# A change to a kernel

A Trainium2 kernel in Tile for eight cores. Each change is traced through the code before it is run; then its result is given, and at the end why.

## The inputs

From the reference program:

~~~python
kernel_name = 'mk_seq_postln_d1_jaxref_r4_a9acad'
~~~

The reference program's inputs, by name, type and shape, before any split over the cores:

~~~text
L0_attn_x: bfloat16 [4, 1024, 256]
L0_attn_W_qkv: bfloat16 [768, 256]
L0_attn_W_out: bfloat16 [256, 256]
L0_ffn_shared_w1: bfloat16 [1024, 256]
L0_ffn_shared_b1: bfloat16 [1024]
L0_ffn_shared_w2: bfloat16 [256, 1024]
L0_ffn_shared_b2: bfloat16 [256]
L0_ffn_router_w: bfloat16 [8, 256]
L0_ffn_router_b: bfloat16 [8]
L0_ffn_spec_w1: bfloat16 [8, 1024, 256]
L0_ffn_spec_b1: bfloat16 [8, 1024]
L0_ffn_spec_w2: bfloat16 [8, 256, 1024]
L0_ffn_spec_b2: bfloat16 [8, 256]
~~~

## The kernel

This version passes the check below.

~~~python
import numpy as np
import ml_dtypes
import concourse.tile as tile
import concourse.bass as bass
from concourse import mybir
BF = mybir.dt.bfloat16
F16 = mybir.dt.float16
F32 = mybir.dt.float32
I32 = mybir.dt.int32
U32 = mybir.dt.uint32
AF = mybir.ActivationFunctionType
ALU = mybir.AluOpType
AX = mybir.AxisListType
ET = mybir.EngineType
PSUM = bass.MemoryType.PSUM
NT = 4
NE = 8
LN_EPS = 1e-5
def input_shard_spec():
    return {"L0_attn_x": (("core_a", "core_b"), None, None)}
def _tables():
    p = np.arange(128)
    ident = np.eye(128)
    tri = (p[:, None] < p[None, :]).astype(np.float64)
    head = (p[:, None] // 16 == p[None, :] // 16).astype(np.float64)
    head8 = (p[:, None] // 16 == np.arange(8)[None, :]).astype(np.float64)
    ex = np.zeros((128, 2, 128))
    for j in range(2):
        for h in range(8):
            ex[8 * j + h, j, 16 * h:16 * h + 16] = -1.0
    cb = np.concatenate([ident, tri, head, head8, ex.reshape(128, 256)], 1)
    cb = cb.astype(ml_dtypes.bfloat16)
    io8 = np.tile(np.arange(8)[None], (128, 8))
    tm = np.tile(np.repeat(128.0 * (np.arange(8) % 4), 8)[None], (128, 1))
    cf = np.concatenate([io8, tm, p[:, None], np.ones((128, 8)), np.full((128, 1), -0.5),
                         np.full((128, 4), np.e)], 1).astype(np.float32)
    mb = np.zeros((2, 128, 1), np.float32)
    mb[0] = -3e38
    return cb, cf, mb
def kernel(tc, ins, outs):
    nc = tc.nc
    x = ins["L0_attn_x"][0]
    wqkv = ins["L0_attn_W_qkv"]
    wout = ins["L0_attn_W_out"]
    sw1, sb1 = ins["L0_ffn_shared_w1"], ins["L0_ffn_shared_b1"]
    sw2, sb2 = ins["L0_ffn_shared_w2"], ins["L0_ffn_shared_b2"]
    rw, rb = ins["L0_ffn_router_w"], ins["L0_ffn_router_b"]
    ew1, eb1 = ins["L0_ffn_spec_w1"], ins["L0_ffn_spec_b1"]
    ew2, eb2 = ins["L0_ffn_spec_w2"], ins["L0_ffn_spec_b2"]
    out = outs[0].rearrange("b (h t p) d -> (b h) t p d", h=2, p=128)
    tcb, tcf, tmb = _tables()
    dcb, dcf, dmb = (nc.inline_tensor(a, name=n) for a, n in ((tcb, "tcb"), (tcf, "tcf"), (tmb, "tmb")))
    from contextlib import ExitStack
    with ExitStack() as st:
        cst = st.enter_context(tc.tile_pool(name="cst", bufs=1))
        wrk = st.enter_context(tc.tile_pool(name="wrk", bufs=4))
        pmm = st.enter_context(tc.tile_pool(name="pmm", bufs=3, space=PSUM))
        pxg = st.enter_context(tc.tile_pool(name="pxg", bufs=1, space=PSUM))
        pyp = st.enter_context(tc.tile_pool(name="pyp", bufs=2, space=PSUM))
        pac = st.enter_context(tc.tile_pool(name="pac", bufs=1, space=PSUM))
        def mm(shape, dt=F32):
            return pmm.tile(shape, dt, tag="mm", name="mm")
        def yp(shape, dt=F32):
            return pyp.tile(shape, dt, tag="yp", name="yp")
        wqkvT = cst.tile([128, 2, 768], BF, name="wqkvT")
        xT = cst.tile([128, 2, 1024], BF, name="xT")
        woT = cst.tile([128, 2, 272], BF, name="woT")
        mb = cst.tile([128, 1], F32, name="mb")
        cb = cst.tile([128, tcb.shape[1]], BF, name="cb")
        cf = cst.tile([128, tcf.shape[1]], F32, name="cf")
        won = cst.tile([128, 2, 256], BF, name="won")
        rwn = cst.tile([8, 256], BF, name="rwn")
        b1n = cst.tile([72, 128], BF, name="b1n")
        b2n = cst.tile([9, 256], BF, name="b2n")
        rbb = cst.tile([128, 8], BF, name="rbb")
        nc.sync.dma_start_transpose(out=xT[:], in_=x[:, :])
        nc.sync.dma_start_transpose(out=wqkvT[:], in_=wqkv[:, :])
        nc.sync.dma_start_transpose(out=woT[:, :, 0:256], in_=wout[:, :])
        nc.scalar.dma_start(out=cb[:], in_=dcb[:, :])
        nc.scalar.dma_start(out=rwn[:], in_=rw[:, :])
        nc.scalar.dma_start(out=won[:], in_=wout[:, :].rearrange("(k p) f -> p k f", p=128))
        nc.scalar.dma_start(out=cf[:], in_=dcf[:, :])
        nc.scalar.dma_start(out=rbb[:], in_=rb[:].partition_broadcast(128))
        nc.scalar.dma_start(out=b1n[0:64], in_=eb1[:, :].rearrange("e (c p) -> (e c) p", p=128))
        nc.scalar.dma_start(out=b1n[64:72], in_=sb1[:].rearrange("(c p) -> c p", p=128))
        nc.scalar.dma_start(out=b2n[0:8], in_=eb2[:, :])
        nc.scalar.dma_start(out=b2n[8:9], in_=sb2[:].rearrange("(o f) -> o f", o=1))
        hp_ = nc.gpsimd.partition_id() % 2
        nc.gpsimd.dma_start(out=mb[:], in_=dmb[bass.ds(hp_, 1)].rearrange("o p f -> (o p) f"))
        hf = nc.tensor.partition_id() % 2
        own = [bass.ds(hf * 512 + t * 128, 128) for t in range(NT)]
        ownall = bass.ds(hf * 512, 512)
        w1 = [cst.tile([128, 2, 1024], BF, name=f"w1_{e}") for e in range(NE + 1)]
        w2 = [cst.tile([128, 8, 256], BF, name=f"w2_{e}") for e in range(NE + 1)]
        nc.sync.dma_start_transpose(out=w1[NE][:], in_=sw1[:, :])
        nc.sync.dma_start_transpose(out=w2[NE][:], in_=sw2[:, :])
        for e in range(NE):
            nc.sync.dma_start_transpose(out=w1[e][:], in_=ew1[e])
            nc.sync.dma_start_transpose(out=w2[e][:], in_=ew2[e])
        ident = cb[:, 0:128]
        tri = cb[:, 128:256]
        bd = cb[:, 256:392]
        hd8 = cb[:, 384:392]
        ex = cb[:, 392:648].rearrange("p (j c) -> p j c", j=2)
        io8 = cf[:, 0:64].rearrange("p (a b) -> p a b", b=8)
        tmul = cf[:, 64:128].rearrange("p (a b) -> p a b", b=8)
        pcol = cf[:, 128:129]
        one8 = cf[:, 129:137]
        mhalf = cf[:, 137:138]
        econ = cf[:, 138:142]
        va = cst.tile([128, 8, 2, 136], BF, name="va")
        ones = cst.tile([128, 128], BF, name="ones")
        iot = cst.tile([128, 513], F16, name="iot")
        yst = [cst.tile([128, 2, 512], BF, name=f"yst{i}") for i in range(2)]
        comb = cst.tile([128, NT, 9], BF, name="comb")
        snap = cst.tile([128, NT, 2, 144], BF, name="snap")
        nc.gpsimd.memset(va[:, :, :, 128:136], 1.0)
        nc.gpsimd.memset(ones[:], 1.0)
        nc.gpsimd.iota(iot[:], pattern=[[1, 513]], base=0, channel_multiplier=0, allow_small_or_imprecise_dtypes=True)
        nc.gpsimd.memset(comb[:], 1.0)
        for y_ in yst:
            nc.gpsimd.memset(y_[:], 0.0)
        for t in range(NT):
            nc.gpsimd.tensor_copy(snap[:, t, :, 136:144], hd8.unsqueeze(1).to_broadcast([128, 2, 8]))
        io0 = iot[:, 0:512]
        io1 = iot[:, 1:513]
        nc.scalar.preload_act_table(AF.Exp)
        def proj(alloc, cols, toks):
            ps = alloc([128, 2, 256])
            for i in range(2):
                for k in range(2):
                    nc.tensor.matmul(ps[:, i, :], lhsT=xT[:, k, toks[i]], rhs=wqkvT[:, k, cols], start=(k == 0), stop=(k == 1))
            return ps
        Q, K, V = slice(0, 256), slice(256, 512), slice(512, 768)
        pre = [slice(t * 128, (t + 1) * 128) for t in range(NT)]
        mx = cst.tile([128, NT, 16], BF, name="mx")
        for i in range(2):
            q = proj(mm, Q, own[2 * i:2 * i + 2])
            nc.vector.tensor_reduce(mx[:, 2 * i:2 * i + 2, :].rearrange("p t h -> p (t h)"),
                                    q[:].rearrange("p t (h d) -> p (t h) d", d=16), axis=AX.X, op=ALU.max)
        kk = cst.tile([128, 8, 256], BF, name="kk")
        def kv(i, toks, bias):
            kp = proj(mm, K, toks)
            ko = kk[:, 2 * i:2 * i + 2, :]
            if bias is None:
                nc.scalar.activation(ko, kp[:], AF.Exp)
            else:
                nc.scalar.activation(ko, kp[:], AF.Exp, bias=bias)
            vp = proj(yp, V, toks)
            for a in range(2):
                (nc.vector.tensor_copy if a == 0 else nc.scalar.copy)(
                    va[:, 2 * i + a, :, 0:128], vp[:, a, :].rearrange("p (j c) -> p j c", j=2))
        run2 = pxg.tile([128, 512], F32, tag="xg", name="run")
        run = run2[:, 0:272].rearrange("p (j c) -> p j c", j=2)
        def accum(t):
            for j in range(2):
                nc.tensor.matmul(run[:, j, :], lhsT=kk[:, t, j * 128:(j + 1) * 128], rhs=va[:, t, j, :],
                                 start=(t == 0 and j == 0), stop=False, skip_group_check=True)
        kv(0, pre[0:2], mb[:])
        kv(1, pre[2:4], mb[:])
        mxp = mm([16, 512], BF)
        for t in range(NT):
            nc.tensor.transpose(mxp[:, t * 128:(t + 1) * 128], mx[:, t, :], ident)
        mxT = cst.tile([16, 512], BF, name="mxT")
        nc.vector.tensor_copy(mxT[:], mxp[:])
        kv(2, own[0:2], None)
        qT = pac.tile([128, 2, 512], F32, tag="acc", name="qT")
        eT = cst.tile([128, 2, 512], BF, name="eT")
        for j in range(2):
            for k in range(2):
                nc.tensor.matmul(qT[:, j, :], lhsT=wqkvT[:, k, j * 128:(j + 1) * 128], rhs=xT[:, k, ownall], start=(k == 0), stop=False)
        for j in range(2):
            nc.tensor.matmul(qT[:, j, :], lhsT=ex[0:16, j, :], rhs=mxT[:], start=False, stop=True)
            nc.scalar.activation(eT[:, j, :], qT[:, j, :], AF.Exp)
        kv(3, own[2:4], None)
        for t in range(4):
            accum(t)
        hs = cst.tile([128, NT, 2, 136], BF, name="hs")
        bdb = bd.unsqueeze(1).to_broadcast([128, 2, 136])
        def snapshot(t):
            nc.vector.tensor_tensor(snap[:, t, :, 0:136], run, bdb, op=ALU.mult)
            hp = yp([128, 2, 136])
            for j in range(2):
                nc.tensor.matmul(hp[:, j, :], lhsT=kk[0:64, 4 + t, j * 128:(j + 1) * 128], rhs=va[0:64, 4 + t, j, :],
                                 start=(j == 0), stop=True, skip_group_check=True)
            nc.vector.tensor_tensor(hs[:, t], hp[:], bdb, op=ALU.mult)
            if t < NT - 1:
                accum(4 + t)
        rwT = cst.tile([128, 2, 8], BF, name="rwT")
        glo = cst.tile([128, 2, 8], BF, name="glo")
        srw = cst.tile([128, 8], F32, name="srw")
        rbf = cst.tile([128, 8], F32, name="rbf")
        b1T = cst.tile([128, 72], F32, name="b1T")
        def fold():
            rwp = mm([128, 2, 8], BF)
            for k in range(2):
                nc.tensor.transpose(rwp[:, k, :], rwn[:, k * 128:(k + 1) * 128], ident[0:8, 0:8])
            nc.vector.tensor_copy(rwT[:], rwp[:])
            gp = mm([128, 3, 8])
            for j in range(2):
                for k in range(2):
                    nc.tensor.matmul(gp[:, j, :], lhsT=won[:, k, j * 128:(j + 1) * 128], rhs=rwT[:, k, :],
                                     start=(j == 0 and k == 0), stop=(k == 1), skip_group_check=True)
            for k in range(2):
                nc.tensor.matmul(gp[:, 2, :], lhsT=ones[:], rhs=rwT[:, k, :], start=False, stop=(k == 1), skip_group_check=True)
            nc.vector.tensor_copy(woT[:, :, 256:264], gp[:, 0:2, :])
            nc.vector.tensor_tensor(glo[:], gp[:, 0:2, :], woT[:, :, 256:264], op=ALU.subtract)
            nc.vector.tensor_copy(srw[:], gp[:, 2, :])
            nc.gpsimd.tensor_copy(rbf[:], rbb[:])
            b1p = mm([128, 72], BF)
            nc.tensor.transpose(b1p[:], b1n[:], ident[0:72, 0:72])
            nc.vector.tensor_copy(b1T[:], b1p[:])
        aT = cst.tile([128, 2, 512], BF, name="aT")
        x1 = cst.tile([128, NT, 256], BF, name="x1")
        x1T = cst.tile([128, 2, 512], BF, name="x1T")
        lg = cst.tile([128, NT, 8], F32, name="lg")
        m8 = cst.tile([128, NT, 8], F32, name="m8")
        i8 = cst.tile([128, NT, 8], U32, name="i8")
        ats, zs, mvs, rss = {}, {}, {}, {}
        def stA(t):
            num = mm([128, 2, 144])
            for j in range(2):
                nc.tensor.matmul(num[:, j, :], lhsT=eT[:, j, pre[t]], rhs=snap[:, t, j, :], start=(j == 0), stop=False, skip_group_check=True)
            for j in range(2):
                nc.tensor.matmul(num[64:128, j, 0:136], lhsT=eT[:, j, t * 128 + 64:t * 128 + 128], rhs=hs[:, t, j, :], start=False, stop=True, skip_group_check=True)
            ds_ = wrk.tile([128, 2, 8], F32, name="ds")
            nc.vector.tensor_scalar(ds_[:], num[:, :, 136:144], scalar1=4e-6, scalar2=None, op0=ALU.mult)
            nc.vector.tensor_tensor(ds_[:], num[:, :, 128:136], ds_[:], op=ALU.max)
            rc = wrk.tile([128, 2, 8], F32, name="rc")
            nc.vector.reciprocal(rc[:], ds_[:])
            at = wrk.tile([128, 2, 8, 16], BF, name="at")
            nc.vector.tensor_tensor(at[:], num[:, :, 0:128].rearrange("p j (h e) -> p j h e", e=16),
                                    rc[:].unsqueeze(3).to_broadcast([128, 2, 8, 16]), op=ALU.mult)
            ats[t] = at
        def stB(t):
            if t % 2 == 0:
                zs[t // 2] = pac.tile([128, 2, 512], F32, tag="acc", name="zz")
            z = zs[t // 2][:, t % 2, 0:264]
            for k in range(2):
                nc.tensor.matmul(z[:, k * 128:(k + 1) * 128], lhsT=xT[:, k, own[t]], rhs=ident, start=(k == 0), stop=False, skip_group_check=True)
                nc.tensor.matmul(z[:, 256:264], lhsT=xT[:, k, own[t]], rhs=rwT[:, k, :], start=False, stop=False, skip_group_check=True)
            ap_ = yp([128, 2, 128], BF)
            for j in range(2):
                nc.tensor.transpose(ap_[:, j, :], ats[t][:, j].rearrange("p h e -> p (h e)"), ident)
            nc.scalar.copy(aT[:, :, pre[t]], ap_[:])
            for j in range(2):
                nc.tensor.matmul(z, lhsT=aT[:, j, pre[t]], rhs=woT[:, j, 0:264], start=False, stop=False, skip_group_check=True)
            for j in range(2):
                nc.tensor.matmul(z[:, 256:264], lhsT=aT[:, j, pre[t]], rhs=glo[:, j, :], start=False, stop=(j == 1), skip_group_check=True)
        def stats(ps):
            bs = wrk.tile([128, 6], F32, name="bs")
            nc.vector.bn_stats(bs[:], ps)
            mv = wrk.tile([128, 2], F32, name="mv")
            nc.vector.bn_aggr(mv[:], bs[:])
            ve = wrk.tile([128, 1], F32, name="ve")
            nc.gpsimd.tensor_scalar(ve[:], mv[:, 1:2], scalar1=LN_EPS, scalar2=1.0, op0=ALU.add, op1=ALU.mult)
            rs = wrk.tile([128, 1], F32, name="rs")
            nc.gpsimd.tensor_tensor(rs[:], ve[:], mhalf, op=ALU.pow)
            return mv, rs
        def stC(t):
            mvs[t], rss[t] = stats(zs[t // 2][:, t % 2, 0:256])
        def stD(t):
            z, mv, rs = zs[t // 2][:, t % 2, 0:264], mvs[t], rss[t]
            nc.vector.tensor_scalar(x1[:, t, :], z[:, 0:256], scalar1=mv[:, 0:1], scalar2=rs[:], op0=ALU.subtract, op1=ALU.mult)
            l1 = wrk.tile([128, 8], F32, name="l1")
            nc.vector.scalar_tensor_tensor(l1[:], in0=srw[:], scalar=mv[:, 0:1], in1=z[:, 256:264], op0=ALU.mult, op1=ALU.subtract, reverse1=True)
            nc.vector.scalar_tensor_tensor(lg[:, t, :], in0=l1[:], scalar=rs[:], in1=rbf[:], op0=ALU.mult, op1=ALU.add)
            nc.vector.max(m8[:, t, :], lg[:, t, :])
            nc.vector.max_index(i8[:, t, :], m8[:, t, :], lg[:, t, :])
            xp = mm([128, 2, 128], BF)
            for k in range(2):
                nc.tensor.transpose(xp[:, k, :], x1[:, t, k * 128:(k + 1) * 128], ident)
            nc.scalar.copy(x1T[:, :, pre[t]], xp[:])
        snapshot(0)
        fold()
        snapshot(1)
        stA(0)
        snapshot(2)
        stA(1)
        stB(0)
        snapshot(3)
        stC(0)
        stA(2)
        stB(1)
        stD(0)
        stC(1)
        stA(3)
        stB(2)
        stD(1)
        stC(2)
        stB(3)
        stD(2)
        stC(3)
        stD(3)
        nc.scalar.preload_act_table(AF.Gelu_apprx_tanh)
        mk = cst.tile([128, 2, NT, 8], BF, name="mk")
        for c in range(2):
            nc.vector.tensor_tensor(mk[:, c], io8[:, 0:4, :], i8[:, :, c:c + 1].to_broadcast([128, NT, 8]), op=ALU.is_equal)
        msum = cst.tile([128, NT, 8], BF, name="msum")
        nc.vector.tensor_tensor(msum[:], mk[:, 0], mk[:, 1], op=ALU.add)
        rk = yp([128, 5, 8])
        ms2 = msum[:].rearrange("p t e -> p (t e)")
        rk2 = rk[:].rearrange("p t e -> p (t e)")
        for t in range(NT):
            nc.tensor.matmul(rk2[:, 32:40], lhsT=ones[:], rhs=ms2[:, 8 * t:8 * t + 8], start=(t == 0), stop=(t == NT - 1), skip_group_check=True)
        nc.tensor.matmul(rk2[:, 0:32], lhsT=tri, rhs=ms2, start=False, stop=False, skip_group_check=True)
        for t in range(1, NT):
            nc.tensor.matmul(rk2[:, 8 * t:32], lhsT=ones[:], rhs=ms2[:, 0:32 - 8 * t], start=False, stop=(t == NT - 1), skip_group_check=True)
        c8 = cst.tile([128, 8], F32, name="c8")
        off = cst.tile([128, 8], F32, name="off")
        rg = cst.tile([128, 16], I32, name="rg")
        rm = cst.tile([128, NT, 8], F32, name="rm")
        nc.vector.tensor_copy(c8[:], rk2[:, 32:40])
        nc.vector.tensor_scalar(rg[:, 0:8], c8[:], scalar1=96.0, scalar2=3.0, op0=ALU.max, op1=ALU.add)
        nc.vector.tensor_single_scalar(rg[:, 0:8], rg[:, 0:8], -4, op=ALU.bitwise_and)
        nc.vector.scalar_tensor_tensor(rm[:].rearrange("p t e -> p (t e)"), in0=rk2[:, 0:32], scalar=1.0, in1=ms2, op0=ALU.add, op1=ALU.mult)
        rgo = cst.tile([128, 8], I32, name="rgo")
        why = "counts are clamped to 96..512 by max() and by the 512 tokens of a core; offsets are prefix sums of counts that total 1024"
        def ld(eng, ap, lo, hi):
            return nc.values_load(ap, engines=[eng], min_val=lo, max_val=hi, skip_runtime_bounds_check_because=why)
        def regs(e):
            r = {}
            for eng, obj in ((ET.DVE, nc.vector), (ET.PE, nc.tensor), (ET.Activation, nc.scalar)):
                n = ld(eng, rg[0:1, e:e + 1], 96, 512)
                s1 = obj.shape_register(e)
                obj.move_shape([s1], [[(1, n)]])
                r[eng] = s1
            return r
        hsh = cst.tile([128, 8, 512], BF, name="hsh")
        hx = [cst.tile([128, 8, 512], BF, name=f"hx{i}") for i in range(2)]
        xg = [cst.tile([128, 2, 512], BF, name=f"xg{i}") for i in range(2)]
        yall = cst.tile([128, 2, 1536], BF, name="yall")
        R = {}
        def up_sh(c):
            up = mm([128, 512])
            for k in range(2):
                nc.tensor.matmul(up[:], lhsT=w1[NE][:, k, c * 128:(c + 1) * 128], rhs=x1T[:, k, :], start=(k == 0), stop=(k == 1))
            nc.scalar.activation(hsh[:, c, :], up[:], AF.Gelu_apprx_tanh, bias=b1T[:, 64 + c:65 + c])
        def hot(e):
            v1 = R[e][ET.DVE]
            r = []
            for t in range(NT):
                o = wrk.tile([128, 512], BF, name="oh", bufs=8)
                nc.vector.tensor_scalar(o[:].shape_from_register(v1), io1.shape_from_register(v1), scalar1=rm[:, t, e:e + 1], scalar2=None, op0=ALU.is_equal)
                r.append(o)
            return r
        def disp(e, k, oh):
            pe, v1 = R[e][ET.PE], R[e][ET.DVE]
            ps = pxg.tile([128, 512], F32, tag="xg", name="xgp")
            for t in range(NT):
                nc.tensor.matmul(ps[:].shape_from_register(pe), lhsT=x1[:, t, k * 128:(k + 1) * 128],
                                 rhs=oh[t][:].shape_from_register(pe), start=(t == 0), stop=(t == NT - 1))
            nc.vector.tensor_copy(xg[e % 2][:, k, :].shape_from_register(v1), ps[:].shape_from_register(v1))
        def upc(e, c):
            pe, ac = R[e][ET.PE], R[e][ET.Activation]
            up = mm([128, 512])
            for k in range(2):
                nc.tensor.matmul(up[:].shape_from_register(pe), lhsT=w1[e][:, k, c * 128:(c + 1) * 128],
                                 rhs=xg[e % 2][:, k, :].shape_from_register(pe), start=(k == 0), stop=(k == 1))
            nc.scalar.activation(hx[e % 2][:, c, :].shape_from_register(ac), up[:].shape_from_register(ac), AF.Gelu_apprx_tanh, bias=b1T[:, e * 8 + c:e * 8 + c + 1])
        def down(e):
            pe, v1 = R[e][ET.PE], R[e][ET.DVE]
            for k in range(2):
                ps = yp([128, 512])
                for c in range(8):
                    nc.tensor.matmul(ps[:].shape_from_register(pe), lhsT=w2[e][:, c, k * 128:(k + 1) * 128],
                                     rhs=hx[e % 2][:, c, :].shape_from_register(pe), start=(c == 0), stop=(c == 7))
                    if c % 2 == 1 and c < 7:
                        yield
                nc.vector.tensor_copy(yst[e % 2][:, k, :].shape_from_register(v1), ps[:].shape_from_register(v1))
                yield
            eng, obj = (ET.Pool, nc.gpsimd) if e < NE - 1 else (ET.DVE, nc.vector)
            o = ld(eng, rgo[0:1, e:e + 1], 0, 1024)
            obj.tensor_copy(yall[:, :, bass.ds(o, 512)], yst[e % 2][:])
        R[0] = regs(0)
        oh = hot(0)
        w = cst.tile([128, 2, NT], F32, name="w")
        e2 = cst.tile([128, NT], F32, name="e2")
        for c in range(4):
            up_sh(c)
        disp(0, 0, oh)
        for c in range(4, 8):
            up_sh(c)
        disp(0, 1, oh)
        acc = pac.tile([128, NT, 256], F32, tag="acc", name="acc")
        def down_sh():
            for c in range(8):
                for t in range(NT):
                    nc.tensor.matmul(acc[:, t, :], lhsT=hsh[:, c, t * 128:(t + 1) * 128], rhs=w2[NE][:, c, :],
                                     start=(c == 0 and t % 2 == 0), stop=False, skip_group_check=True)
                yield
        nc.gpsimd.tensor_tensor(e2[:], m8[:, :, 1], m8[:, :, 0], op=ALU.subtract)
        nc.gpsimd.tensor_tensor(e2[:], econ, e2[:], op=ALU.pow)
        nc.gpsimd.tensor_scalar(w[:, 0], e2[:], scalar1=1.0, scalar2=1.0, op0=ALU.add, op1=ALU.mult)
        nc.vector.reciprocal(w[:, 0], w[:, 0])
        nc.vector.tensor_tensor(w[:, 1], e2[:], w[:, 0], op=ALU.mult)
        nc.vector.tensor_tensor_scan(off[:], data0=one8, data1=c8[:], initial=0.0, op0=ALU.mult, op1=ALU.add)
        nc.vector.tensor_tensor(off[:], off[:], c8[:], op=ALU.subtract)
        nc.vector.tensor_copy(rgo[:], off[:])
        sel = cst.tile([128, 8, 512], BF, name="sel")
        mts = cst.tile([128, 24], F32, name="mts")
        tk = cst.tile([128, 8], F32, name="tk")
        cT = cst.tile([9, 512], BF, name="cT")
        def tables():
            cw = cst.tile([128, 2, NT, 8], F32, name="cw")
            for c in range(2):
                nc.vector.tensor_tensor(cw[:, c], mk[:, c], w[:, c].unsqueeze(2).to_broadcast([128, NT, 8]), op=ALU.mult)
            nc.vector.tensor_tensor(comb[:, :, 0:8], cw[:, 0], cw[:, 1], op=ALU.add)
            dst = cst.tile([128, NT, 8], F32, name="dst")
            nc.vector.tensor_tensor(dst[:], rm[:], off[:].unsqueeze(1).to_broadcast([128, NT, 8]), op=ALU.add)
            dsel = cst.tile([128, 2, NT, 8], F32, name="dsel")
            dd = cst.tile([128, 8], F32, name="dd")
            for c in range(2):
                nc.vector.tensor_tensor(dsel[:, c], dst[:], mk[:, c], op=ALU.mult)
            nc.vector.tensor_reduce(dd[:], dsel[:].rearrange("p c t e -> p (c t) e"), axis=AX.X, op=ALU.add)
            di = cst.tile([128, 8], I32, name="di")
            nc.vector.tensor_scalar(di[:], dd[:], scalar1=-1.0, scalar2=None, op0=ALU.add)
            qi = cst.tile([128, 8], I32, name="qi")
            bi = cst.tile([128, 8], I32, name="bi")
            qf = cst.tile([128, 8], F32, name="qf")
            nc.vector.tensor_single_scalar(qi[:], di[:], 127, op=ALU.bitwise_and)
            nc.vector.tensor_single_scalar(bi[:], di[:], 7, op=ALU.arith_shift_right)
            nc.vector.tensor_copy(qf[:], qi[:])
            bm = cst.tile([128, 8, 8], F32, name="bm")
            nc.vector.tensor_tensor(bm[:], io8, bi[:].unsqueeze(2).to_broadcast([128, 8, 8]), op=ALU.is_equal)
            rr = cst.tile([128, 8, 3, 8], BF, name="rr")
            nc.gpsimd.tensor_scalar(rr[:, :, 0, :], bm[:], scalar1=pcol, scalar2=1.0, op0=ALU.mult, op1=ALU.mult)
            nc.gpsimd.tensor_tensor(rr[:, :, 1, :], bm[:], tmul, op=ALU.mult)
            nc.gpsimd.tensor_tensor(rr[:, :, 2, :], bm[:], w[:].rearrange("p c t -> p (c t)").unsqueeze(2).to_broadcast([128, 8, 8]), op=ALU.mult)
            yield
            cp = mm([9, 512], BF)
            for t in range(NT):
                nc.tensor.transpose(cp[:, t * 128:(t + 1) * 128], comb[:, t, :], ident)
            nc.vector.tensor_copy(cT[:], cp[:])
            qoh = cst.tile([128, 8, 128], BF, name="qoh")
            for i in range(8):
                nc.vector.tensor_scalar(qoh[:, i, :], io0[:, 0:128], scalar1=qf[:, i:i + 1], scalar2=None, op0=ALU.is_equal)
            yield
            for t in range(NT):
                nc.tensor.matmul(acc[:, t, :], lhsT=cT[:, t * 128:(t + 1) * 128], rhs=b2n[:], start=False, stop=False, skip_group_check=True)
                for k in range(2):
                    nc.tensor.matmul(acc[:, t, k * 128:(k + 1) * 128], lhsT=x1T[:, k, t * 128:(t + 1) * 128], rhs=ident, start=False, stop=False, skip_group_check=True)
            yield
            mt = mm([128, 24])
            for i in range(8):
                nc.tensor.matmul(mt[:], lhsT=qoh[:, i, :], rhs=rr[:, i].rearrange("p a b -> p (a b)"), start=(i == 0), stop=(i == 7))
            nc.vector.tensor_copy(mts[:], mt[:])
            nc.vector.tensor_tensor(tk[:], mts[:, 0:8], mts[:, 8:16], op=ALU.add)
        tb = tables()
        R[1] = regs(1)
        prev = down_sh()
        for e in range(NE):
            nxt = hot(e + 1) if e + 1 < NE else None
            for c in range(8):
                upc(e, c)
                next(prev, None)
                if nxt and c == 1:
                    disp(e + 1, 0, nxt)
                if nxt and c == 4:
                    disp(e + 1, 1, nxt)
                if c == 5 and e + 2 < NE:
                    R[e + 2] = regs(e + 2)
                if e == 1 and c % 2 == 0:
                    next(tb, None)
            for _ in prev:
                pass
            prev = down(e)
            if e == 1:
                for _ in tb:
                    pass
            if e >= 2:
                for b in ((e - 2,) if e < NE - 1 else (5, 6, 7)):
                    nc.gpsimd.tensor_scalar(sel[:, b, :], io0, scalar1=tk[:, b:b + 1], scalar2=mts[:, 16 + b:17 + b], op0=ALU.is_equal, op1=ALU.mult)
        for _ in prev:
            pass
        ybs = []
        for b in range(8):
            tp = (mm if b % 2 else yp)([128, 2, 128], BF)
            for k in range(2):
                nc.tensor.transpose(tp[:, k, :], yall[:, k, b * 128:(b + 1) * 128], ident)
            yb = wrk.tile([128, 256], BF, name="yb", bufs=8)
            (nc.scalar.copy if b % 2 else nc.vector.tensor_copy)(yb[:], tp[:].rearrange("p k c -> p (k c)"))
            ybs.append(yb)
        every = [cst.tile([128, 8, 256], BF, name=f"ev{t}") for t in range(NT)]
        fin = cst.tile([128, NT, 256], BF, name="fin")
        def norm(t):
            mv, rs = mvs[t], rss[t]
            nc.vector.tensor_scalar(fin[:, t, :], acc[:, t, :], scalar1=mv[:, 0:1], scalar2=rs[:], op0=ALU.subtract, op1=ALU.mult)
        for t in range(NT):
            for b in range(8):
                nc.tensor.matmul(acc[:, t, :], lhsT=sel[:, b, t * 128:(t + 1) * 128], rhs=ybs[b][:], start=False, stop=(b == 7), skip_group_check=True)
            mvs[t], rss[t] = stats(acc[:, t, :])
            if t:
                norm(t - 1)
        norm(NT - 1)
        with tc.collective(replica_groups=[list(range(8))], shared_outs=[e[:] for e in every], sems=NT) as cc:
            for t in range(NT):
                cc.remote_dma_broadcast_einops(every[t][:], fin[:, t, :], remote_sem=cc.sems[t], repeat="R p f -> S p R f")
            for t in range(NT):
                cc.wait_inc(cc.sems[t], 16, acquire=[every[t][:]])
        for t in range(NT):
            nc.sync.dma_start(out=out[:, t].rearrange("r p d -> p r d"), in_=every[t][:])
~~~

## The check

Each version is built for the chip and then run in the instruction-level simulator with its race detector on. The run must end, and the outputs must be finite and agree with the reference within bounds. A version can fail by a data race, a semaphore race, a deadlock, NaN or inf, wrong values, a read of memory that it has not written, or a refusal by the build. The simulator fills memory that was never written with NaN and refuses most reads of bytes that still belong to an earlier tile. Tile gives a tile its slot at its first write; tiles of one tag take their slots in the order in which the code first writes them, while other ready work may be reordered; a deadlock over slots is found when the kernel is built.

## Change 1, to the kernel above

~~~diff
--- before.py
+++ after.py
@@ -58,13 +58,15 @@
         pxg = st.enter_context(tc.tile_pool(name="pxg", bufs=1, space=PSUM))
         pyp = st.enter_context(tc.tile_pool(name="pyp", bufs=2, space=PSUM))
         pac = st.enter_context(tc.tile_pool(name="pac", bufs=1, space=PSUM))
+        order = ExitStack()
+        order.enter_context(tc.manual_schedule())
         def mm(shape, dt=F32):
             return pmm.tile(shape, dt, tag="mm", name="mm")
         def yp(shape, dt=F32):
             return pyp.tile(shape, dt, tag="yp", name="yp")
         wqkvT = cst.tile([128, 2, 768], BF, name="wqkvT")
         xT = cst.tile([128, 2, 1024], BF, name="xT")
-        woT = cst.tile([128, 2, 272], BF, name="woT")
+        woT = cst.tile([128, 2, 256], BF, name="woT")
         mb = cst.tile([128, 1], F32, name="mb")
         cb = cst.tile([128, tcb.shape[1]], BF, name="cb")
         cf = cst.tile([128, tcf.shape[1]], F32, name="cf")
@@ -73,9 +75,10 @@
         b1n = cst.tile([72, 128], BF, name="b1n")
         b2n = cst.tile([9, 256], BF, name="b2n")
         rbb = cst.tile([128, 8], BF, name="rbb")
+        nc.sync.dma_start_transpose(out=wqkvT[:, :, 0:256], in_=wqkv[0:256, :])
         nc.sync.dma_start_transpose(out=xT[:], in_=x[:, :])
-        nc.sync.dma_start_transpose(out=wqkvT[:], in_=wqkv[:, :])
-        nc.sync.dma_start_transpose(out=woT[:, :, 0:256], in_=wout[:, :])
+        nc.sync.dma_start_transpose(out=wqkvT[:, :, 256:768], in_=wqkv[256:768, :])
+        nc.sync.dma_start_transpose(out=woT[:], in_=wout[:, :])
         nc.scalar.dma_start(out=cb[:], in_=dcb[:, :])
         nc.scalar.dma_start(out=rwn[:], in_=rw[:, :])
         nc.scalar.dma_start(out=won[:], in_=wout[:, :].rearrange("(k p) f -> p k f", p=128))
@@ -90,6 +93,11 @@
         hf = nc.tensor.partition_id() % 2
         own = [bass.ds(hf * 512 + t * 128, 128) for t in range(NT)]
         ownall = bass.ds(hf * 512, 512)
+        wz = cst.tile([128, 512], BF, name="wz")
+        nc.vector.memset(wz[:], 0.0)
+        for i in range(12):
+            wp = yp([128, 512])
+            nc.tensor.matmul(wp[:], lhsT=wz[:, 0:128], rhs=wz[:], start=True, stop=True)
         w1 = [cst.tile([128, 2, 1024], BF, name=f"w1_{e}") for e in range(NE + 1)]
         w2 = [cst.tile([128, 8, 256], BF, name=f"w2_{e}") for e in range(NE + 1)]
         nc.sync.dma_start_transpose(out=w1[NE][:], in_=sw1[:, :])
@@ -114,17 +122,18 @@
         yst = [cst.tile([128, 2, 512], BF, name=f"yst{i}") for i in range(2)]
         comb = cst.tile([128, NT, 9], BF, name="comb")
         snap = cst.tile([128, NT, 2, 144], BF, name="snap")
+        rbf = cst.tile([128, 8], F32, name="rbf")
         nc.gpsimd.memset(va[:, :, :, 128:136], 1.0)
+        for t in range(NT):
+            nc.gpsimd.tensor_copy(snap[:, t, :, 136:144], hd8.unsqueeze(1).to_broadcast([128, 2, 8]))
         nc.gpsimd.memset(ones[:], 1.0)
+        nc.gpsimd.tensor_copy(rbf[:], rbb[:])
         nc.gpsimd.iota(iot[:], pattern=[[1, 513]], base=0, channel_multiplier=0, allow_small_or_imprecise_dtypes=True)
         nc.gpsimd.memset(comb[:], 1.0)
         for y_ in yst:
             nc.gpsimd.memset(y_[:], 0.0)
-        for t in range(NT):
-            nc.gpsimd.tensor_copy(snap[:, t, :, 136:144], hd8.unsqueeze(1).to_broadcast([128, 2, 8]))
         io0 = iot[:, 0:512]
         io1 = iot[:, 1:513]
-        nc.scalar.preload_act_table(AF.Exp)
         def proj(alloc, cols, toks):
             ps = alloc([128, 2, 256])
             for i in range(2):
@@ -138,8 +147,12 @@
             q = proj(mm, Q, own[2 * i:2 * i + 2])
             nc.vector.tensor_reduce(mx[:, 2 * i:2 * i + 2, :].rearrange("p t h -> p (t h)"),
                                     q[:].rearrange("p t (h d) -> p (t h) d", d=16), axis=AX.X, op=ALU.max)
+        qT = pac.tile([128, 2, 512], F32, tag="acc", name="qT")
+        for j in range(2):
+            for k in range(2):
+                nc.tensor.matmul(qT[:, j, :], lhsT=wqkvT[:, k, j * 128:(j + 1) * 128], rhs=xT[:, k, ownall], start=(k == 0), stop=False)
         kk = cst.tile([128, 8, 256], BF, name="kk")
-        def kv(i, toks, bias):
+        def kv(i, toks, bias, copy):
             kp = proj(mm, K, toks)
             ko = kk[:, 2 * i:2 * i + 2, :]
             if bias is None:
@@ -147,49 +160,47 @@
             else:
                 nc.scalar.activation(ko, kp[:], AF.Exp, bias=bias)
             vp = proj(yp, V, toks)
-            for a in range(2):
-                (nc.vector.tensor_copy if a == 0 else nc.scalar.copy)(
-                    va[:, 2 * i + a, :, 0:128], vp[:, a, :].rearrange("p (j c) -> p j c", j=2))
+            copy(va[:, 2 * i:2 * i + 2, :, 0:128], vp[:].rearrange("p t (j c) -> p t j c", j=2))
         run2 = pxg.tile([128, 512], F32, tag="xg", name="run")
         run = run2[:, 0:272].rearrange("p (j c) -> p j c", j=2)
         def accum(t):
             for j in range(2):
                 nc.tensor.matmul(run[:, j, :], lhsT=kk[:, t, j * 128:(j + 1) * 128], rhs=va[:, t, j, :],
                                  start=(t == 0 and j == 0), stop=False, skip_group_check=True)
-        kv(0, pre[0:2], mb[:])
-        kv(1, pre[2:4], mb[:])
+        kv(0, pre[0:2], mb[:], nc.vector.tensor_copy)
         mxp = mm([16, 512], BF)
         for t in range(NT):
             nc.tensor.transpose(mxp[:, t * 128:(t + 1) * 128], mx[:, t, :], ident)
         mxT = cst.tile([16, 512], BF, name="mxT")
         nc.vector.tensor_copy(mxT[:], mxp[:])
-        kv(2, own[0:2], None)
-        qT = pac.tile([128, 2, 512], F32, tag="acc", name="qT")
+        kv(1, pre[2:4], mb[:], nc.vector.tensor_copy)
+        accum(0)
+        accum(1)
         eT = cst.tile([128, 2, 512], BF, name="eT")
         for j in range(2):
-            for k in range(2):
-                nc.tensor.matmul(qT[:, j, :], lhsT=wqkvT[:, k, j * 128:(j + 1) * 128], rhs=xT[:, k, ownall], start=(k == 0), stop=False)
+            nc.tensor.matmul(qT[:, j, :], lhsT=ex[0:16, j, :], rhs=mxT[:], start=False, stop=True)
+        kv(2, own[0:2], None, nc.scalar.copy)
         for j in range(2):
-            nc.tensor.matmul(qT[:, j, :], lhsT=ex[0:16, j, :], rhs=mxT[:], start=False, stop=True)
             nc.scalar.activation(eT[:, j, :], qT[:, j, :], AF.Exp)
-        kv(3, own[2:4], None)
-        for t in range(4):
-            accum(t)
+        accum(2)
+        accum(3)
+        kv(3, own[2:4], None, nc.vector.tensor_copy)
         hs = cst.tile([128, NT, 2, 136], BF, name="hs")
         bdb = bd.unsqueeze(1).to_broadcast([128, 2, 136])
         def snapshot(t):
             nc.vector.tensor_tensor(snap[:, t, :, 0:136], run, bdb, op=ALU.mult)
+            if t < NT - 1:
+                accum(4 + t)
+        def half(t):
             hp = yp([128, 2, 136])
             for j in range(2):
                 nc.tensor.matmul(hp[:, j, :], lhsT=kk[0:64, 4 + t, j * 128:(j + 1) * 128], rhs=va[0:64, 4 + t, j, :],
                                  start=(j == 0), stop=True, skip_group_check=True)
             nc.vector.tensor_tensor(hs[:, t], hp[:], bdb, op=ALU.mult)
-            if t < NT - 1:
-                accum(4 + t)
         rwT = cst.tile([128, 2, 8], BF, name="rwT")
         glo = cst.tile([128, 2, 8], BF, name="glo")
+        ghi = cst.tile([128, 2, 8], BF, name="ghi")
         srw = cst.tile([128, 8], F32, name="srw")
-        rbf = cst.tile([128, 8], F32, name="rbf")
         b1T = cst.tile([128, 72], F32, name="b1T")
         def fold():
             rwp = mm([128, 2, 8], BF)
@@ -203,10 +214,9 @@
                                      start=(j == 0 and k == 0), stop=(k == 1), skip_group_check=True)
             for k in range(2):
                 nc.tensor.matmul(gp[:, 2, :], lhsT=ones[:], rhs=rwT[:, k, :], start=False, stop=(k == 1), skip_group_check=True)
-            nc.vector.tensor_copy(woT[:, :, 256:264], gp[:, 0:2, :])
-            nc.vector.tensor_tensor(glo[:], gp[:, 0:2, :], woT[:, :, 256:264], op=ALU.subtract)
+            nc.vector.tensor_copy(ghi[:], gp[:, 0:2, :])
+            nc.vector.tensor_tensor(glo[:], gp[:, 0:2, :], ghi[:], op=ALU.subtract)
             nc.vector.tensor_copy(srw[:], gp[:, 2, :])
-            nc.gpsimd.tensor_copy(rbf[:], rbb[:])
             b1p = mm([128, 72], BF)
             nc.tensor.transpose(b1p[:], b1n[:], ident[0:72, 0:72])
             nc.vector.tensor_copy(b1T[:], b1p[:])
@@ -233,20 +243,22 @@
                                     rc[:].unsqueeze(3).to_broadcast([128, 2, 8, 16]), op=ALU.mult)
             ats[t] = at
         def stB(t):
-            if t % 2 == 0:
-                zs[t // 2] = pac.tile([128, 2, 512], F32, tag="acc", name="zz")
-            z = zs[t // 2][:, t % 2, 0:264]
-            for k in range(2):
-                nc.tensor.matmul(z[:, k * 128:(k + 1) * 128], lhsT=xT[:, k, own[t]], rhs=ident, start=(k == 0), stop=False, skip_group_check=True)
-                nc.tensor.matmul(z[:, 256:264], lhsT=xT[:, k, own[t]], rhs=rwT[:, k, :], start=False, stop=False, skip_group_check=True)
+            if t == 0:
+                zs[0] = pac.tile([128, NT, 256], F32, tag="acc", name="zz")
+            z = zs[0][:, t, :]
+            zl = run2[:, 272 + 8 * t:280 + 8 * t]
+            for k in range(2):
+                nc.tensor.matmul(z[:, k * 128:(k + 1) * 128], lhsT=xT[:, k, own[t]], rhs=ident, start=(k == 0 and t % 2 == 0), stop=False, skip_group_check=True)
+                nc.tensor.matmul(zl, lhsT=xT[:, k, own[t]], rhs=rwT[:, k, :], start=False, stop=False, skip_group_check=True)
             ap_ = yp([128, 2, 128], BF)
             for j in range(2):
                 nc.tensor.transpose(ap_[:, j, :], ats[t][:, j].rearrange("p h e -> p (h e)"), ident)
             nc.scalar.copy(aT[:, :, pre[t]], ap_[:])
             for j in range(2):
-                nc.tensor.matmul(z, lhsT=aT[:, j, pre[t]], rhs=woT[:, j, 0:264], start=False, stop=False, skip_group_check=True)
-            for j in range(2):
-                nc.tensor.matmul(z[:, 256:264], lhsT=aT[:, j, pre[t]], rhs=glo[:, j, :], start=False, stop=(j == 1), skip_group_check=True)
+                nc.tensor.matmul(z, lhsT=aT[:, j, pre[t]], rhs=woT[:, j, :], start=False, stop=(j == 1), skip_group_check=True)
+            for j in range(2):
+                nc.tensor.matmul(zl, lhsT=aT[:, j, pre[t]], rhs=ghi[:, j, :], start=False, stop=False, skip_group_check=True)
+                nc.tensor.matmul(zl, lhsT=aT[:, j, pre[t]], rhs=glo[:, j, :], start=False, stop=(j == 1), skip_group_check=True)
         def stats(ps):
             bs = wrk.tile([128, 6], F32, name="bs")
             nc.vector.bn_stats(bs[:], ps)
@@ -257,41 +269,66 @@
             rs = wrk.tile([128, 1], F32, name="rs")
             nc.gpsimd.tensor_tensor(rs[:], ve[:], mhalf, op=ALU.pow)
             return mv, rs
+        ml = cst.tile([128, NT, 2], F32, name="ml")
+        rl = cst.tile([128, NT], F32, name="rl")
         def stC(t):
-            mvs[t], rss[t] = stats(zs[t // 2][:, t % 2, 0:256])
-        def stD(t):
-            z, mv, rs = zs[t // 2][:, t % 2, 0:264], mvs[t], rss[t]
-            nc.vector.tensor_scalar(x1[:, t, :], z[:, 0:256], scalar1=mv[:, 0:1], scalar2=rs[:], op0=ALU.subtract, op1=ALU.mult)
-            l1 = wrk.tile([128, 8], F32, name="l1")
-            nc.vector.scalar_tensor_tensor(l1[:], in0=srw[:], scalar=mv[:, 0:1], in1=z[:, 256:264], op0=ALU.mult, op1=ALU.subtract, reverse1=True)
-            nc.vector.scalar_tensor_tensor(lg[:, t, :], in0=l1[:], scalar=rs[:], in1=rbf[:], op0=ALU.mult, op1=ALU.add)
-            nc.vector.max(m8[:, t, :], lg[:, t, :])
-            nc.vector.max_index(i8[:, t, :], m8[:, t, :], lg[:, t, :])
+            z = zs[0][:, t, :]
+            bs = wrk.tile([128, 6], F32, name="bs")
+            nc.vector.bn_stats(bs[:], z)
+            nc.vector.bn_aggr(ml[:, t, :], bs[:])
+            ve = wrk.tile([128, 1], F32, name="ve")
+            nc.gpsimd.tensor_scalar(ve[:], ml[:, t, 1:2], scalar1=LN_EPS, scalar2=1.0, op0=ALU.add, op1=ALU.mult)
+            nc.gpsimd.tensor_tensor(rl[:, t:t + 1], ve[:], mhalf, op=ALU.pow)
+        def stX(t):
+            z = zs[0][:, t, :]
+            if t < 2:
+                nb = wrk.tile([128, 1], F32, name="nb")
+                nc.gpsimd.tensor_scalar(nb[:], ml[:, t, 0:1], scalar1=rl[:, t:t + 1], scalar2=-1.0, op0=ALU.mult, op1=ALU.mult)
+                nc.scalar.activation(x1[:, t, :], z, AF.Identity, bias=nb[:], scale=rl[:, t:t + 1])
+            else:
+                nc.vector.tensor_scalar(x1[:, t, :], z, scalar1=ml[:, t, 0:1], scalar2=rl[:, t:t + 1], op0=ALU.subtract, op1=ALU.mult)
             xp = mm([128, 2, 128], BF)
             for k in range(2):
                 nc.tensor.transpose(xp[:, k, :], x1[:, t, k * 128:(k + 1) * 128], ident)
             nc.scalar.copy(x1T[:, :, pre[t]], xp[:])
+        def logit(i):
+            t0, t1 = 2 * i, 2 * i + 2
+            sm = wrk.tile([128, 2, 8], F32, name="sm")
+            nc.gpsimd.tensor_tensor(sm[:], srw[:].unsqueeze(1).to_broadcast([128, 2, 8]), ml[:, t0:t1, 0:1].to_broadcast([128, 2, 8]), op=ALU.mult)
+            l1 = wrk.tile([128, 2, 8], F32, name="l1")
+            nc.vector.tensor_tensor(l1[:], run2[:, 272 + 16 * i:288 + 16 * i].rearrange("p (t e) -> p t e", e=8), sm[:], op=ALU.subtract)
+            nc.vector.tensor_tensor(l1[:], l1[:], rl[:, t0:t1].unsqueeze(2).to_broadcast([128, 2, 8]), op=ALU.mult)
+            nc.vector.tensor_tensor(lg[:, t0:t1, :], l1[:], rbf[:].unsqueeze(1).to_broadcast([128, 2, 8]), op=ALU.add)
+            for t in range(t0, t1):
+                nc.vector.max(m8[:, t, :], lg[:, t, :])
+                nc.vector.max_index(i8[:, t, :], m8[:, t, :], lg[:, t, :])
+        half(0)
+        fold()
+        half(1)
         snapshot(0)
-        fold()
+        stA(0)
         snapshot(1)
-        stA(0)
-        snapshot(2)
+        half(2)
         stA(1)
         stB(0)
-        snapshot(3)
-        stC(0)
+        snapshot(2)
+        half(3)
         stA(2)
         stB(1)
-        stD(0)
+        stC(0)
+        snapshot(3)
+        stA(3)
+        stX(0)
         stC(1)
-        stA(3)
         stB(2)
-        stD(1)
+        stX(1)
+        stB(3)
+        logit(0)
         stC(2)
-        stB(3)
-        stD(2)
         stC(3)
-        stD(3)
+        stX(2)
+        stX(3)
+        logit(1)
         nc.scalar.preload_act_table(AF.Gelu_apprx_tanh)
         mk = cst.tile([128, 2, NT, 8], BF, name="mk")
         for c in range(2):
@@ -468,9 +505,9 @@
             if e == 1:
                 for _ in tb:
                     pass
-            if e >= 2:
-                for b in ((e - 2,) if e < NE - 1 else (5, 6, 7)):
-                    nc.gpsimd.tensor_scalar(sel[:, b, :], io0, scalar1=tk[:, b:b + 1], scalar2=mts[:, 16 + b:17 + b], op0=ALU.is_equal, op1=ALU.mult)
+            if 2 <= e < 6:
+                for b in (2 * e - 4, 2 * e - 3):
+                    nc.vector.tensor_scalar(sel[:, b, :], io0, scalar1=tk[:, b:b + 1], scalar2=mts[:, 16 + b:17 + b], op0=ALU.is_equal, op1=ALU.mult)
         for _ in prev:
             pass
         ybs = []
@@ -493,6 +530,7 @@
             if t:
                 norm(t - 1)
         norm(NT - 1)
+        order.close()
         with tc.collective(replica_groups=[list(range(8))], shared_outs=[e[:] for e in every], sems=NT) as cc:
             for t in range(NT):
                 cc.remote_dma_broadcast_einops(every[t][:], fin[:, t, :], remote_sem=cc.sems[t], repeat="R p f -> S p R f")
~~~

### Trace

1. The diff, hunk by hunk.
- `tc.manual_schedule()` is entered after the pools and closed before `tc.collective`.
- `woT` shrinks from 272 to 256 columns. The `wqkvT` transpose is split into columns 0:256 and 256:768.
- `wz` and twelve dummy matmuls into tag `yp` are added.
- The Pool setup is reordered, with `rbf` moved there. The Exp preload is dropped.
- `qT`'s first matmuls move ahead of `kv`. `kv` makes one copy for two tiles. `accum` calls are interleaved.
- `snapshot` is split into `snapshot` and `half`. `ghi` replaces `woT[:, :, 256:264]`.
- `zz` becomes one `[128, 4, 256]` tile in tag `acc`. Router logits move to `run2[:, 272:304]`.
- `stD` becomes `stX` and `logit`, with new `ml`, `rl`, `nb`, `sm`.
- `sel` moves from Pool to DVE at e = 2..5.

2. Manual order and slots. If instructions keep the written order, can a slot wait refer to something later? That needs a tile first written before the last reader of the tile whose slot it takes.
- Tag `mm` (3 slots): q0, q1, kp0, mxp, kp1, kp2, kp3, rwp, gp, b1p, then `num` and `xp`, later `up`, `cp`, `mt` and the `tp` of odd b. Each is read to its end inside the function that makes it.
- Tag `yp` (2 slots): twelve `wp`, never read, so each is finished at its own write; then vp0..3, hp, `ap_`, rk and, at the end, the `tp` of even b, each consumed locally. `down` holds one across yields, but nothing else takes `yp` in the loop until `down` moves on.
- Tag `acc`: qT is last read by the two Exp activations into `eT`, before `stB(0)`. zz is last read in `stX(3)`, before `down_sh`.
- Tag `xg`: run2 is last read in `logit(1)`, before `disp(0, 0)`.
- `oh` has 8 slots and at most two groups of 4 alive.
No backward edge is found.

3. `wrk` tiles at 4 slots. `bs` and `ve` are used 4 times in `stC` and 4 times in `stats`, each consumed on the spot. `mv` and `rs` are now made only by the final `stats`, 4 of each. `nb`, `sm` and `l1` have two each. `at` has 4, kept in `ats` until `stB`. All fit.

4. Split transposes. `wqkvT[:, :, 0:256]` receives 256 rows by 256 columns, the form already used for `woT[:, :, 0:256]`. The second receives 512 rows into 256:768. Together they cover 768, and all are on the SP queue, so there is one transposing stream. Closed.

5. `run2` and its written bits. `accum(0)` with j=0 is the only `start=True` into `run2`. The Trainium skill's PSUM page says such a matmul clears the bits of the whole 2 KiB bank for the quadrants written. It writes columns 0:136; j=1 finds clear bits at 136:272 and overwrites. `zl` for t=0 is 272:280 and for t=3 is 296:304; 304 × 4 = 1216 bytes, inside the bank. Its first matmul, k=0 with `start=False`, finds clear bits and overwrites; k=1, `ghi` and `glo` then add. Could a later `start=True` in that bank wipe a partial sum? `accum(1..6)` have `start=False`, and the next `start=True` is `disp`, after `logit(1)`. Could bits at 272:304 be set already? `run` spans only 0:272. Closed.

6. `zz` banks. Each t takes 1 KiB, so t=0,1 share bank 0 and t=2,3 bank 1. `start=(k == 0 and t % 2 == 0)`: `stB(0)` clears bank 0 and writes 0:128; k=1 overwrites 128:256; `stB(1)` finds 256:512 clear and overwrites. `stB(2)` clears bank 1 only. Then `woT` matmuls add over all 256. Each t is complete with its own two `woT` matmuls. Closed.

7. Bank conflicts. DVE `snapshot(2)` reads run2 after PE wrote `zl` there; ACT `stX(0)` and DVE `stC(1)` both read bank 0 of zz. The Trainium skill says even two reads from different engines collide. Each pair lies within one PSUM tile, and Tile serializes two engines on one bank of one tensor. Manual ordering fixes positions; no printed line switches off the dependencies. Closed on that basis.

8. Attention state order. `kv(0)`, `kv(1)`, then `accum(0)`, `accum(1)`, later `accum(2)`, `accum(3)`: prefix tiles 0..3 are in `kk` and `va` by then. `snapshot(0)` reads run after four accums, then `accum(4)`; `snapshot(1)` holds 0..4; `snapshot(3)` holds 0..6 and adds none. These are the old sums. `half(t)` reads `kk[0:64, 4 + t]`: t=0,1 from `kv(2)`, t=2,3 from `kv(3)`, all earlier.
`stA(0)` follows `half(0)` and `snapshot(0)`; `stA(1)` follows `snapshot(1)`; `stA(2)` follows `snapshot(2)` and `half(2)`; `stA(3)` follows `snapshot(3)`. Nothing is read before it is written.

9. `qT`. j=0 and j=1 sit in separate banks, each opened by k=0. The `ex` matmuls with `start=False, stop=True` come later, after `mxT`; matmuls in between go to other tags, thus other banks. `eT` follows both. The sum is unchanged.

10. `kv` copy: `vp` rearranged to `[128, 2, 2, 128]` into `va[:, 2i:2i+2, :, 0:128]`. The shapes agree; PSUM is read by DVE or ACT only; columns 128:136 still come from the Pool memset.

11. Fold and `rbf`. `ghi` is the bf16 rounding of `gp` and `glo` the remainder, both before `stB(0)`. No remaining line reads `woT` past 256. `rbf` is written on Pool from SBUF `rbb` before `logit`. The four `snap` copies cover 136:144. Closed.

12. Statistics and `stX`. `bn_aggr` writes `ml[:, t, :]`; Pool writes `rl[:, t:t + 1]`. `nb = mean * rl * -1`, so ACT gives `z * rl - mean * rl`, the old normalised value up to rounding. ACT may read PSUM, and both scalars are `[128, 1]` SBUF operands. Is Identity in the active table? The Trainium skill lists identity as filler in every set and says a back-end pass loads tables where needed, which also covers the dropped Exp preload. For t=2,3 DVE uses the old formula.

13. `logit`. `sm = srw * mean` on Pool uses SBUF only. `l1 = run2 slice - sm` has one PSUM input; i=0 takes 272:288, i=1 takes 288:304. Times `rl`, plus `rbf`, equals the old `reverse1` expression. `logit(0)` follows `stC(1)` and `stB(1)`; `logit(1)` follows `stC(3)`. `m8` and `i8` are filled for all t before `mk`.

14. `sel` on DVE: e=2 gives b=0,1; e=5 gives 6,7; all eight are covered. `tk` and `mts` are finished when `tb` is drained at e=1. Both pointer scalars are F32, one dtype as the skill requires. Pool's `yall` copies and the DVE one for e=7 are unchanged.

15. Space and warm-up. SBUF grows by `wz` (1 KiB) and small tiles. PSUM stays 3 + 1 + 2 + 2 = 8 banks. `wz` is zeroed before the dummy matmuls, so their products are finite and unread.

16. Weighing. The riskiest new access is `zl`, accumulating in the bank of the running state with no `start` of its own; it is closed by `start=(t == 0 and j == 0)` in `accum`, which clears 272:304 and is never repeated. The remaining risk is the unprinted behaviour of `manual_schedule`; in written order every wait points backward. The forecast is that the version passes.

Verdict before the run: it passes the check (chance of passing: 85 in 100).

### Result

The version passed the check.

## Why change 1 passed

A near version deadlocked:

~~~text
concourse.bass_interp.DeadlockException: Deadlock detected!
Tile zz_460 (needed by I-461, InstMatmult from kernel.py::249) is waiting for a slot of tag 'acc' of pool 'pac' (bufs=1); all of that tag's slots are held by zz_384.
If the tiles on a line above must be live at the same time, raise bufs= for their tag or give some of them another tag.
Core 0, ins I-462, InstMatmult from kernel.py::250 deadlocked waiting for instruction I-461, InstMatmult from kernel.py::249 to start in instruction I-462
Core 0, ins I-463, InstMatmult from kernel.py::249 deadlocked waiting for instruction I-462, InstMatmult from kernel.py::250 to start in instruction I-463
[cut]
~~~

From that version to this one (the hunks that bear on the fault; 4 others are left out):

~~~diff
--- before.py
+++ after.py
@@ -243,10 +244,11 @@
             ats[t] = at
         def stB(t):
-            if t % 2 == 0:
-                zs[t // 2] = pac.tile([128, 2, 512], F32, tag="acc", name="zz")
-            z = zs[t // 2][:, t % 2, 0:264]
-            for k in range(2):
-                nc.tensor.matmul(z[:, k * 128:(k + 1) * 128], lhsT=xT[:, k, own[t]], rhs=ident, start=(k == 0), stop=False, skip_group_check=True)
-                nc.tensor.matmul(z[:, 256:264], lhsT=xT[:, k, own[t]], rhs=rwT[:, k, :], start=False, stop=False, skip_group_check=True)
+            if t == 0:
+                zs[0] = pac.tile([128, NT, 256], F32, tag="acc", name="zz")
+            z = zs[0][:, t, :]
+            zl = run2[:, 272 + 8 * t:280 + 8 * t]
+            for k in range(2):
+                nc.tensor.matmul(z[:, k * 128:(k + 1) * 128], lhsT=xT[:, k, own[t]], rhs=ident, start=(k == 0 and t % 2 == 0), stop=False, skip_group_check=True)
+                nc.tensor.matmul(zl, lhsT=xT[:, k, own[t]], rhs=rwT[:, k, :], start=False, stop=False, skip_group_check=True)
             ap_ = yp([128, 2, 128], BF)
             for j in range(2):
@@ -254,7 +256,8 @@
             nc.scalar.copy(aT[:, :, pre[t]], ap_[:])
             for j in range(2):
-                nc.tensor.matmul(z, lhsT=aT[:, j, pre[t]], rhs=woT[:, j, 0:264], start=False, stop=False, skip_group_check=True)
-            for j in range(2):
-                nc.tensor.matmul(z[:, 256:264], lhsT=aT[:, j, pre[t]], rhs=glo[:, j, :], start=False, stop=(j == 1), skip_group_check=True)
+                nc.tensor.matmul(z, lhsT=aT[:, j, pre[t]], rhs=woT[:, j, :], start=False, stop=(j == 1), skip_group_check=True)
+            for j in range(2):
+                nc.tensor.matmul(zl, lhsT=aT[:, j, pre[t]], rhs=ghi[:, j, :], start=False, stop=False, skip_group_check=True)
+                nc.tensor.matmul(zl, lhsT=aT[:, j, pre[t]], rhs=glo[:, j, :], start=False, stop=(j == 1), skip_group_check=True)
         def stats(ps):
             bs = wrk.tile([128, 6], F32, name="bs")
@@ -270,5 +273,5 @@
         rl = cst.tile([128, NT], F32, name="rl")
         def stC(t):
-            z = zs[t // 2][:, t % 2, 0:256]
+            z = zs[0][:, t, :]
             bs = wrk.tile([128, 6], F32, name="bs")
             nc.vector.bn_stats(bs[:], z)
@@ -278,5 +281,5 @@
             nc.gpsimd.tensor_tensor(rl[:, t:t + 1], ve[:], mhalf, op=ALU.pow)
         def stX(t):
-            z = zs[t // 2][:, t % 2, 0:256]
+            z = zs[0][:, t, :]
             if t < 2:
                 nb = wrk.tile([128, 1], F32, name="nb")
@@ -294,5 +297,5 @@
             nc.gpsimd.tensor_tensor(sm[:], srw[:].unsqueeze(1).to_broadcast([128, 2, 8]), ml[:, t0:t1, 0:1].to_broadcast([128, 2, 8]), op=ALU.mult)
             l1 = wrk.tile([128, 2, 8], F32, name="l1")
-            nc.vector.tensor_tensor(l1[:], zs[i][:, :, 256:264], sm[:], op=ALU.subtract)
+            nc.vector.tensor_tensor(l1[:], run2[:, 272 + 16 * i:288 + 16 * i].rearrange("p (t e) -> p t e", e=8), sm[:], op=ALU.subtract)
             nc.vector.tensor_tensor(l1[:], l1[:], rl[:, t0:t1].unsqueeze(2).to_broadcast([128, 2, 8]), op=ALU.mult)
             nc.vector.tensor_tensor(lg[:, t0:t1, :], l1[:], rbf[:].unsqueeze(1).to_broadcast([128, 2, 8]), op=ALU.add)
~~~

The likeliest break was the single `acc` slot under written order. The near version allocated `zz` whenever `t % 2 == 0`, so `stB(2)` needed a second `zz` from `pac` (bufs=1). The first was still to be read by `stX(1)` and by `logit(0)`, which used `zs[i][:, :, 256:264]`; both are written after `stB(2)` in the call order of the passing version, which no printed hunk changes. In manual order the matmul waits for a release that lies behind it: the message says `zz_460` is waiting while "all of that tag's slots are held by zz_384". That the holder's remaining readers are `stX(1)` and `logit(0)` is likely; the message does not name them.

The passing version makes one tile, `if t == 0: zs[0] = pac.tile([128, NT, 256], ...)`, 4 KiB per partition, the same two banks. Dropping the logit columns is what makes four 256-column rows fit; they go to `run2[:, 272 + 8 * t:280 + 8 * t]`, in a bank the running state already holds.

Sharing banks needs care with written bits: `start=(k == 0 and t % 2 == 0)` opens each `zz` bank once, and the only `start=True` into `run2` is `accum(0)` at j=0, before any logits. The PSUM page gives that bank-wide clearing rule; the slot rule comes from the message and code.

The trace in hindsight. Step 2 decided it: it took the tags in turn and found `zz` last read in `stX(3)`, before `down_sh`, and run2 last read in `logit(1)`, before `disp(0, 0)`. Steps 5 and 6 closed the accumulation risk with correct columns, 272:304 and 256 per tile. Step 7 says "ACT `stX(0)` and DVE `stC(1)` both read bank 0 of zz" among pairs that might collide; that is true, and its ordering rests on Tile's tracking. Step 7 and step 2 both depend on the unprinted `manual_schedule`; the pass settles that the build found no slot cycle and the simulator reported no race, while the chip was not run.

To carry over. When a manual order is imposed on a kernel with bufs=1 tags, check for each new tile's first write that every reader of the tile it replaces is written earlier; where tiles are merged into a bank, check that no `start=True` comes there while another group in that bank still has matmuls to add.
